# Combine stage after the experts: groups of unequal width, and the layer-norm shift moved from the Vector engine to GpSimd

A Trainium2 kernel in raw Bass, reviewed for correctness before it was run.

## The reference

~~~python
import numpy as np
import jax
import jax.numpy as jnp
def _softmax(x, axis=-1):
    return jax.nn.softmax(x, axis=axis)
def _gelu(x):
    return jax.nn.gelu(x, approximate=True)
def _silu(x):
    return jax.nn.silu(x)
def _sigmoid(x):
    return jax.nn.sigmoid(x)
def _layernorm(x, axis=-1, eps=1e-05):
    m = jnp.mean(x, axis=axis, keepdims=True)
    v = jnp.var(x, axis=axis, keepdims=True)
    return (x - m) / jnp.sqrt(v + eps)
def _scatter_add(tgt, idx, src, axis=0):
    return tgt.at[idx].add(src)
def _segment_sum(src, seg, n):
    return jax.ops.segment_sum(src, seg, n)
kernel_name = 'mk_sandwich_d1_jaxref_r8_c9979f'
def setup_inputs(seed: int=0):
    np.random.seed(seed)
    _w = jnp.asarray
    def _L0_attn_setup():
        import jax, jax.numpy as jnp
        import numpy as np
        D_MODEL = 128
        N_HEADS = 32
        D_INNER = 2 * D_MODEL
        HEADDIM = D_INNER // N_HEADS
        D_STATE = 128
        D_CONV = 4
        CONV_DIM = D_INNER + 2 * D_STATE
        D_IN_PROJ = 2 * D_INNER + 2 * D_STATE + N_HEADS
        D_FF = 512
        B, L = (2, 256)
        def layernorm(x, w, b, eps=1e-05):
            mu = jnp.mean(x, axis=-1, keepdims=True)
            var = jnp.mean(jnp.square(x - mu), axis=-1, keepdims=True)
            return (x - mu) * jax.lax.rsqrt(var + eps) * w + b
        def causal_conv1d(x, w, b):
            K = w.shape[1]
            xp = jnp.pad(x, ((0, 0), (K - 1, 0), (0, 0)))
            Ln = x.shape[1]
            y = b
            for k in range(K):
                y = y + xp[:, k:k + Ln, :] * w[:, k]
            return y
        def ssd_scan(xh, dt, Bm, Cm, A):
            dA = jnp.exp(dt * A)
            dBx = dt[..., None] * xh
            b, l, h, p = xh.shape
            n = Bm.shape[-1]
            def step(hst, inp):
                dA_t, dBx_t, B_t, C_t = inp
                hst = hst * dA_t[:, :, None, None] + dBx_t[..., None] * B_t[:, None, None, :]
                y = jnp.einsum('bhpn,bn->bhp', hst, C_t)
                return (hst, y)
            xs = (jnp.moveaxis(dA, 1, 0), jnp.moveaxis(dBx, 1, 0), jnp.moveaxis(Bm, 1, 0), jnp.moveaxis(Cm, 1, 0))
            h0 = jnp.zeros((b, h, p, n), dtype=xh.dtype)
            _, ys = jax.lax.scan(step, h0, xs)
            return jnp.moveaxis(ys, 0, 1)
        def mamba2_mixer(xn, in_proj_w, conv_w, conv_b, dt_bias, A_log, D_skip, rms_w, out_proj_w):
            zxbcdt = xn @ in_proj_w
            z = zxbcdt[..., :D_INNER]
            xBC = zxbcdt[..., D_INNER:D_INNER + CONV_DIM]
            dt = zxbcdt[..., D_INNER + CONV_DIM:]
            dt = jax.nn.softplus(dt + dt_bias)
            xBC = jax.nn.silu(causal_conv1d(xBC, conv_w, conv_b))
            x_ssm = xBC[..., :D_INNER]
            Bm = xBC[..., D_INNER:D_INNER + D_STATE]
            Cm = xBC[..., D_INNER + D_STATE:]
            A = -jnp.exp(A_log)
            xh = x_ssm.reshape(*x_ssm.shape[:-1], N_HEADS, HEADDIM)
            y = ssd_scan(xh, dt, Bm, Cm, A)
            y = y + D_skip[None, None, :, None] * xh
            y = y.reshape(*y.shape[:-2], D_INNER)
            y = y * jax.nn.silu(z)
            y = y * jax.lax.rsqrt(jnp.mean(jnp.square(y), axis=-1, keepdims=True) + 1e-05) * rms_w
            return y @ out_proj_w
        key = jax.random.key(seed)
        ks = jax.random.split(key, 12)
        s = 0.02
        dt = jnp.exp(jax.random.uniform(ks[1], (N_HEADS,)) * (np.log(0.1) - np.log(0.001)) + np.log(0.001))
        dt_bias = dt + jnp.log(-jnp.expm1(-dt))
        return {'x': jax.random.normal(ks[0], (B, L, D_MODEL), jnp.float32), 'ln_w': jnp.ones((D_MODEL,), jnp.float32), 'ln_b': jnp.zeros((D_MODEL,), jnp.float32), 'in_proj_w': jax.random.normal(ks[2], (D_MODEL, D_IN_PROJ), jnp.float32) * s, 'conv_w': jax.random.normal(ks[3], (CONV_DIM, D_CONV), jnp.float32) * 0.3, 'conv_b': jnp.zeros((CONV_DIM,), jnp.float32), 'dt_bias': dt_bias.astype(jnp.float32), 'A_log': jnp.log(jax.random.uniform(ks[4], (N_HEADS,), minval=1.0, maxval=16.0)).astype(jnp.float32), 'D_skip': jnp.ones((N_HEADS,), jnp.float32), 'rms_w': jnp.ones((D_INNER,), jnp.float32), 'out_proj_w': jax.random.normal(ks[5], (D_INNER, D_MODEL), jnp.float32) * s, 'mlp_w1': jax.random.normal(ks[6], (D_MODEL, D_FF), jnp.float32) * s, 'mlp_b1': jnp.zeros((D_FF,), jnp.float32), 'mlp_w2': jax.random.normal(ks[7], (D_FF, D_MODEL), jnp.float32) * s, 'mlp_b2': jnp.zeros((D_MODEL,), jnp.float32)}
    _L0_attn_in = _L0_attn_setup()
    def _L0_ffn_setup():
        import jax, jax.numpy as jnp
        import numpy as np
        import math
        E = 8
        K = 2
        CF = 1.2
        D = 128
        H = 512
        key = jax.random.key(seed)
        k0, k1, k2, k3 = jax.random.split(key, 4)
        B, T = (8, 256)
        x_btd = jax.random.normal(k0, (B, T, D), jnp.float32)
        Wr = jax.random.normal(k1, (D, E), jnp.float32) / np.sqrt(D)
        br = jnp.zeros((E,), jnp.float32)
        W1 = jax.random.normal(k2, (E, D, H), jnp.float32) / np.sqrt(D)
        b1 = jnp.zeros((E, H), jnp.float32)
        W2 = jax.random.normal(k3, (E, H, D), jnp.float32) / np.sqrt(H)
        b2 = jnp.zeros((E, D), jnp.float32)
        return dict(x_btd=x_btd, Wr=Wr, br=br, W1=W1, b1=b1, W2=W2, b2=b2)
    _L0_ffn_in = _L0_ffn_setup()
    _d = {'L0_attn_x': _L0_attn_in['x'], 'L0_attn_ln_w': _L0_attn_in['ln_w'], 'L0_attn_ln_b': _L0_attn_in['ln_b'], 'L0_attn_in_proj_w': _L0_attn_in['in_proj_w'], 'L0_attn_conv_w': _L0_attn_in['conv_w'], 'L0_attn_conv_b': _L0_attn_in['conv_b'], 'L0_attn_dt_bias': _L0_attn_in['dt_bias'], 'L0_attn_A_log': _L0_attn_in['A_log'], 'L0_attn_D_skip': _L0_attn_in['D_skip'], 'L0_attn_rms_w': _L0_attn_in['rms_w'], 'L0_attn_out_proj_w': _L0_attn_in['out_proj_w'], 'L0_attn_mlp_w1': _L0_attn_in['mlp_w1'], 'L0_attn_mlp_b1': _L0_attn_in['mlp_b1'], 'L0_attn_mlp_w2': _L0_attn_in['mlp_w2'], 'L0_attn_mlp_b2': _L0_attn_in['mlp_b2'], 'L0_ffn_Wr': _L0_ffn_in['Wr'], 'L0_ffn_br': _L0_ffn_in['br'], 'L0_ffn_W1': _L0_ffn_in['W1'], 'L0_ffn_b1': _L0_ffn_in['b1'], 'L0_ffn_W2': _L0_ffn_in['W2'], 'L0_ffn_b2': _L0_ffn_in['b2']}
    _x0 = _d['L0_attn_x']
    _d['L0_attn_x'] = jax.random.normal(jax.random.fold_in(jax.random.key(seed), 1), (8, 1024, 128), dtype=_x0.dtype)
    del _x0
    return _d
def reference(L0_attn_x, L0_attn_ln_w, L0_attn_ln_b, L0_attn_in_proj_w, L0_attn_conv_w, L0_attn_conv_b, L0_attn_dt_bias, L0_attn_A_log, L0_attn_D_skip, L0_attn_rms_w, L0_attn_out_proj_w, L0_attn_mlp_w1, L0_attn_mlp_b1, L0_attn_mlp_w2, L0_attn_mlp_b2, L0_ffn_Wr, L0_ffn_br, L0_ffn_W1, L0_ffn_b1, L0_ffn_W2, L0_ffn_b2):
    def _L0_attn_ref(x, ln_w, ln_b, in_proj_w, conv_w, conv_b, dt_bias, A_log, D_skip, rms_w, out_proj_w, mlp_w1, mlp_b1, mlp_w2, mlp_b2):
        import jax, jax.numpy as jnp
        import numpy as np
        D_MODEL = 128
        N_HEADS = 32
        D_INNER = 2 * D_MODEL
        HEADDIM = D_INNER // N_HEADS
        D_STATE = 128
        D_CONV = 4
        CONV_DIM = D_INNER + 2 * D_STATE
        D_IN_PROJ = 2 * D_INNER + 2 * D_STATE + N_HEADS
        D_FF = 512
        B, L = (2, 256)
        def layernorm(x, w, b, eps=1e-05):
            mu = jnp.mean(x, axis=-1, keepdims=True)
            var = jnp.mean(jnp.square(x - mu), axis=-1, keepdims=True)
            return (x - mu) * jax.lax.rsqrt(var + eps) * w + b
        def causal_conv1d(x, w, b):
            K = w.shape[1]
            xp = jnp.pad(x, ((0, 0), (K - 1, 0), (0, 0)))
            Ln = x.shape[1]
            y = b
            for k in range(K):
                y = y + xp[:, k:k + Ln, :] * w[:, k]
            return y
        def ssd_scan(xh, dt, Bm, Cm, A):
            dA = jnp.exp(dt * A)
            dBx = dt[..., None] * xh
            b, l, h, p = xh.shape
            n = Bm.shape[-1]
            def step(hst, inp):
                dA_t, dBx_t, B_t, C_t = inp
                hst = hst * dA_t[:, :, None, None] + dBx_t[..., None] * B_t[:, None, None, :]
                y = jnp.einsum('bhpn,bn->bhp', hst, C_t)
                return (hst, y)
            xs = (jnp.moveaxis(dA, 1, 0), jnp.moveaxis(dBx, 1, 0), jnp.moveaxis(Bm, 1, 0), jnp.moveaxis(Cm, 1, 0))
            h0 = jnp.zeros((b, h, p, n), dtype=xh.dtype)
            _, ys = jax.lax.scan(step, h0, xs)
            return jnp.moveaxis(ys, 0, 1)
        def mamba2_mixer(xn, in_proj_w, conv_w, conv_b, dt_bias, A_log, D_skip, rms_w, out_proj_w):
            zxbcdt = xn @ in_proj_w
            z = zxbcdt[..., :D_INNER]
            xBC = zxbcdt[..., D_INNER:D_INNER + CONV_DIM]
            dt = zxbcdt[..., D_INNER + CONV_DIM:]
            dt = jax.nn.softplus(dt + dt_bias)
            xBC = jax.nn.silu(causal_conv1d(xBC, conv_w, conv_b))
            x_ssm = xBC[..., :D_INNER]
            Bm = xBC[..., D_INNER:D_INNER + D_STATE]
            Cm = xBC[..., D_INNER + D_STATE:]
            A = -jnp.exp(A_log)
            xh = x_ssm.reshape(*x_ssm.shape[:-1], N_HEADS, HEADDIM)
            y = ssd_scan(xh, dt, Bm, Cm, A)
            y = y + D_skip[None, None, :, None] * xh
            y = y.reshape(*y.shape[:-2], D_INNER)
            y = y * jax.nn.silu(z)
            y = y * jax.lax.rsqrt(jnp.mean(jnp.square(y), axis=-1, keepdims=True) + 1e-05) * rms_w
            return y @ out_proj_w
        residual = x
        xn = layernorm(residual, ln_w, ln_b)
        y = mamba2_mixer(xn, in_proj_w, conv_w, conv_b, dt_bias, A_log, D_skip, rms_w, out_proj_w)
        out = y + residual
        h = layernorm(out, ln_w, ln_b)
        h = jax.nn.relu(h @ mlp_w1 + mlp_b1) @ mlp_w2 + mlp_b2
        return h + out
    def _L0_ffn_ref(x_btd, Wr, br, W1, b1, W2, b2):
        import jax, jax.numpy as jnp
        import numpy as np
        import math
        E = 8
        K = 2
        CF = 1.2
        D = 128
        H = 512
        B, T, Dm = x_btd.shape
        N = B * T
        x = x_btd.reshape(N, Dm)
        cap = int(math.ceil(CF * N / E))
        probs = jax.nn.softmax(x @ Wr + br, axis=-1)
        gates, ids = jax.lax.top_k(probs, K)
        flat_ids = ids.reshape(-1)
        flat_g = gates.reshape(-1)
        M = N * K
        order = jnp.lexsort((-flat_g, flat_ids))
        s_ids = flat_ids[order]
        s_tok = (order // K).astype(jnp.int32)
        s_g = flat_g[order]
        counts = jnp.bincount(flat_ids, length=E)
        starts = jnp.concatenate([jnp.zeros((1,), counts.dtype), jnp.cumsum(counts)[:-1]])
        rank = jnp.arange(M) - starts[s_ids]
        valid = rank < cap
        pos = jnp.where(valid, s_ids * cap + rank, E * cap)
        disp_tok = jnp.zeros((E * cap + 1,), jnp.int32).at[pos].set(s_tok)[:E * cap]
        disp_g = jnp.zeros((E * cap + 1,), x.dtype).at[pos].set(s_g)[:E * cap]
        xg = x[disp_tok].reshape(E, cap, Dm)
        h = jax.nn.silu(jnp.einsum('ecd,edh->ech', xg, W1) + b1[:, None, :])
        out = jnp.einsum('ech,ehd->ecd', h, W2) + b2[:, None, :]
        gated = out * disp_g.reshape(E, cap, 1)
        y = jnp.zeros((N, Dm), x.dtype).at[disp_tok].add(gated.reshape(E * cap, Dm))
        return y.reshape(B, T, Dm)
    x = L0_attn_x
    x = x + _layernorm(_L0_attn_ref(_layernorm(x, axis=-1), L0_attn_ln_w, L0_attn_ln_b, L0_attn_in_proj_w, L0_attn_conv_w, L0_attn_conv_b, L0_attn_dt_bias, L0_attn_A_log, L0_attn_D_skip, L0_attn_rms_w, L0_attn_out_proj_w, L0_attn_mlp_w1, L0_attn_mlp_b1, L0_attn_mlp_w2, L0_attn_mlp_b2), axis=-1)
    x = x + _layernorm(_L0_ffn_ref(_layernorm(x, axis=-1), L0_ffn_Wr, L0_ffn_br, L0_ffn_W1, L0_ffn_b1, L0_ffn_W2, L0_ffn_b2), axis=-1)
    return x
_drawn_inputs = setup_inputs
def setup_inputs(seed=0):
    import zlib
    import numpy as np
    out = dict(_drawn_inputs(seed))
    spreads = {'L0_attn_ln_w': (1.0, 0.2),
     'L0_attn_ln_b': (0.0, 0.1),
     'L0_attn_conv_b': (0.0, 0.1),
     'L0_attn_D_skip': (1.0, 0.2),
     'L0_attn_rms_w': (1.0, 0.2),
     'L0_attn_mlp_b1': (0.0, 0.1),
     'L0_attn_mlp_b2': (0.0, 0.1),
     'L0_ffn_br': (0.0, 0.1),
     'L0_ffn_b1': (0.0, 0.1),
     'L0_ffn_b2': (0.0, 0.1)}
    factors = {}
    for name, (base, spread) in spreads.items():
        noise = np.random.default_rng([zlib.crc32(name.encode()), seed]).standard_normal(out[name].shape)
        drawn = base * np.exp(spread * noise) if base else spread * noise
        out[name] = jnp.asarray(drawn.astype(out[name].dtype))
    for name, factor in factors.items():
        out[name] = (out[name] * factor).astype(out[name].dtype)
    return out
~~~

## The kernel before

This version passed the check below.

Parts that the change does not touch are left out, as marked.

~~~python
from contextlib import ExitStack
import concourse.bass as bass
from concourse import mybir
F32 = mybir.dt.float32
BF16 = mybir.dt.bfloat16
I32 = mybir.dt.int32
U32 = mybir.dt.uint32
ALU = mybir.AluOpType
ACT = mybir.ActivationFunctionType
AX = mybir.AxisListType
P = 128
SEQS, LEN, D = 8, 1024, 128
STEPS = LEN // P
TILES = SEQS * STEPS
TOKENS = SEQS * LEN
HEADS, HD, INNER, STATE = 32, 8, 256, 128
TAPS = 4
HALO = TAPS - 1
XBLK = HALO + P
CONV = INNER + 2 * STATE
CHUNK = 64
FF = 512
NF = FF // P
EPS = 1e-5
EXPERTS = 8
CAP = -(-12 * TOKENS // (10 * EXPERTS))
ROWS = 256
ESTEPS = -(-CAP // ROWS)
REGION = ESTEPS * ROWS
SLOTS = EXPERTS * REGION
COLS = SLOTS // P
FILLS = 2 * TOKENS // (8 * P)
ROWLEN = D + 2
STEEP = 2.0 ** 100
FAR = 65536.0
def need(eng, sem, t, back=0):
    value = t + 1 - back
    if not isinstance(value, int) or value > 0:
        eng.wait_ge(sem, value)
carrier = [None]
def need_apart(eng, sem, t, back=0):
    need(eng, sem, t, back)
    if not isinstance(t, int):
# ... lines 44 to 60 left out
def build(nc, x, ln_w, ln_b, in_proj_w, conv_w, conv_b, dt_bias, A_log, D_skip, rms_w, out_proj_w,
          mlp_w1, mlp_b1, mlp_w2, mlp_b2, Wr, br, W1, b1, W2, b2, out):
    table = nc.dram_tensor("token_rows", (TOKENS, ROWLEN), F32, kind="Internal").ap()
    choice = nc.dram_tensor("choice_rows", (2 * TOKENS, D), F32, kind="Internal").ap()
    decays = nc.dram_tensor("decay_rows", (2, P, TILES * HEADS), F32, kind="Internal").ap()
    with ExitStack() as ctx:
        ctx.enter_context(nc.allow_non_contiguous_dma(reason="columns of a few hundred biases, one element a partition"))
        def sb(name, shape, dt=F32):
            return ctx.enter_context(nc.sbuf_tensor(name, shape, dt))
        stage_sems = []
        carrier[0] = nc.alloc_semaphore(name="carrier")
        def sem(name):
            s = nc.alloc_semaphore(name=name)
# ... lines 74 to 86 left out
        filled = nc.alloc_semaphore(name="filled")
        spilled = nc.alloc_semaphore(name="spilled")
# ... lines 89 to 121 left out
        with ExitStack() as st:
            st.callback(stage_over)
            def sbt(name, shape, dt=F32):
                return st.enter_context(nc.sbuf_tensor(name, shape, dt))
            def pst(name, shape):
                return st.enter_context(nc.psum_tensor(name, shape, F32))
            ONACT = 2
            QUARTERS = STEPS // 2
            QT = TILES // QUARTERS
            QC = QT * HEADS
            LOADS, FIRST = 13, 5
            WARM = 9
# ... lines 134 to 196 left out
            def _(g_):
                g_.memset(ones[:, :], 1.0).then_inc(s_ones, 1)
                g_.memset(eps[:, :], EPS).then_inc(s_eps, 1)
                g_.memset(eps2[:, :], EPS * EPS).then_inc(s_eps, 1)
                g_.memset(zrow[:, :], 0.0).then_inc(s_zrow, 1)
# ... lines 202 to 204 left out
                g_.memset(causal[:, :], 1.0).then_inc(s_mask, 1)
                g_.memset(xT[:, 0:SEQS, 0:HALO], 0.0).then_inc(s_halo, 1)
                n = 6
                g_.wait_ge(s_mask, n)
                def keep(ap, base, step, chan, cmp=ALU.is_ge, fill=0.0):
                    nonlocal n
                    g_.affine_select(out=ap, in_=ap, compare_op=cmp, fill=fill, base=base,
                                     pattern=[[step, ap.shape[-1]]], channel_multiplier=chan).then_inc(s_mask, 1)
                    n += 1
                    g_.wait_ge(s_mask, n)
# ... lines 215 to 323 left out
            def _(a):
# ... lines 325 to 334 left out
                def root(g):
                    need(a, s_agg, g)
                    a.activation(sd2[:, group(g)], mv[:, group(g), 1], ACT.Sqrt, bias=eps2[:, 0:1], scale=1.0 + EPS).then_inc(s_root, 1)
                def apply(g):
                    need(a, s_sh, g)
# ... lines 340 to 358 left out
                def ln(q):
                    need(a, s_exp, q)
                    a.activation(flat(work, q), flat(work, q), ACT.Ln, bias=1.0).then_inc(s_ln, 1)
                def powers(q):
                    need(a, s_pc, q)
                    a.activation(flat(pre, q), pC[q], ACT.Exp, scale=-1.0).then_inc(s_pre, 1)
                    a.activation(flat(post, q), pC[q], ACT.Exp).then_inc(s_post, 1)
                for g in range(STEPS):
# ... lines 367 to 377 left out
                kept(QUARTERS - 2)
                a.activation(sd1[:, :], mv[:, :, 1], ACT.Sqrt, bias=eps[:, 0:1]).then_inc(s_root, 1)
                a.activation(expa[:, :], alog[:, :], ACT.Exp).then_inc(s_a, 1)
                exp(0)
# ... lines 382 to 395 left out
            def _(v):
# ... lines 397 to 406 left out
                def invert(g):
                    need(v, s_root, g)
                    v.reciprocal(scale2[:, group(g)], sd2[:, group(g)]).then_inc(s_sc, 1)
                def shift(g):
                    need(v, s_sc, g)
                    need(v, s_agg, g)
                    v.scalar_tensor_tensor(out=shift2[:, group(g)], in0=mv[:, group(g), 0], scalar=-1.0, in1=scale2[:, group(g)],
                                           op0=ALU.mult, op1=ALU.mult).then_inc(s_sh, 1)
                def biased(q):
                    need(v, s_back, q)
# ... lines 417 to 449 left out
                need(v, s_root, STEPS)
                v.reciprocal(rstd[:, :], sd1[:, :]).then_inc(s_all, 1)
                v.wait_ge(s_a, 1)
                v.tensor_scalar(aneg[:, :], expa[:, :], -1.0, None, ALU.mult).then_inc(s_neg, 1)
                biased(2)
                lesser(2)
                v.wait_ge(loaded, 16 * LOADS)
                for c in range(2):
                    v.tensor_scalar(w_out[:, c, :], wo[:, c, :], rmsw[:, c:c + 1], None, ALU.mult).then_inc(s_fold, 1)
                v.wait_ge(s_neg, 1)
                biased(3)
# ... lines 461 to 465 left out
        with ExitStack() as st:
            st.callback(stage_over)
            G2 = 2
            PAIRS = TILES // G2
            W = G2 * P
            WI = G2 * INNER
            BACK = SEQS // G2
            def sbt(name, shape, dt=F32):
                return st.enter_context(nc.sbuf_tensor(name, shape, dt))
            def pst(name, shape=[P, 512]):
                return st.enter_context(nc.psum_tensor(name, shape, F32))
# ... lines 477 to 529 left out
            def _(g):
                def carry_a(p):
# ... lines 532 to 534 left out
                    g.tensor_tensor(heads(sa[:, p % 3, :]), heads(mine(p)), spread(gapA, p), ALU.mult).then_inc(s_sa, 1)
                def scale(p):
                    need(g, s_xt, p)
                    need(g, s_py, p, 3)
# ... lines 539 to 639 left out
            def _(a):
                def first_tap(m):
                    def stage(p):
# ... lines 643 to 650 left out
                        a.activation(by_tile(cv[:, p % 2, m, :]), columns(m)[:, :, 0:P], ACT.Identity,
                                     bias=tap_b[:, m:m + 1], scale=tap_w[:, m, 0:1]).then_inc(s_tap[0][m], 1)
                    return stage
                def silu_b(p):
# ... lines 655 to 691 left out
            def _(v):
# ... lines 693 to 714 left out
                def add_b(p):
                    need(v, s_sb, p)
                    v.tensor_tensor(mine(p), sB[:, p % 2, :], pS[1][:, 0:WI], ALU.add).then_inc(s_st, 1)
                def scaled(p):
                    need(v, s_py, p)
                    need(v, s_y2, p, 2)
                    v.tensor_tensor(heads(y1[:, p % 2, :]), heads(pY[:, 0:WI]), spread(post, p), ALU.mult).then_inc(s_y1, 1)
                def extremes_of(p):
# ... lines 723 to 731 left out
                    if p == 15:
                        v.wait_ge(s_ext, 2)
                        v.reciprocal(inverse[:, :], extreme[:, 1:2]).then_inc(s_inv, 1)
                    if p == 16:
                        v.wait_ge(s_inv, 1)
# ... lines 737 to 742 left out
                v.wait_ge(s_all, 2)
                v.tensor_scalar(steep[0:1, :], farthest[0:1, :], STEEP, None, ALU.is_gt).then_inc(s_all, 1)
        is_steep = nc.values_load(steep[0:1, 0:1], min_val=0, max_val=1,
                                  skip_runtime_bounds_check_because="a comparison wrote it")
        with nc.If(is_steep > 0):
            with ExitStack() as st:
                st.callback(stage_over)
                def sbt(name, shape, dt=F32):
                    return st.enter_context(nc.sbuf_tensor(name, shape, dt))
                def pst(name, shape=[P, 512]):
                    return st.enter_context(nc.psum_tensor(name, shape, F32))
# ... lines 754 to 797 left out
                def _(pe):
                    pe.wait_ge(s_masks, 4)
                    with pe.Fori(0, TILES) as t:
# ... lines 801 to 823 left out
                        with pe.Fori(0, HEADS) as h:
# ... lines 825 to 828 left out
                            pe.matmul(pY[:, bass.ds(HD * h, HD)], wt[:, :], xd[:, bass.ds(HD * h, HD)],
                                      start=True, stop=True).then_inc(s_py, 1)
                        pe.matmul(pS[:, 0:INNER], cs[:, :], at_tile(state, t & (SEQS - 1)), start=True, stop=True).then_inc(s_pi, 1)
                        need(pe, s_xr, t)
                        need(pe, s_ya, t)
# ... lines 834 to 871 left out
                def _(v):
# ... lines 873 to 877 left out
                    with v.Fori(0, TILES) as t:
# ... lines 879 to 897 left out
                        with v.Fori(0, HEADS) as h:
                            v.tensor_scalar(ud[:, :], upto[:, :], da_t[:, bass.ds(h, 1)], None, ALU.mult).then_inc(s_ud, 1)
                            v.wait_ge(s_ed, HEADS * t + h + 1)
                            v.tensor_tensor(wt[:, :], ed[:, :], gram_[:, :], ALU.mult).then_inc(s_w, 1)
# ... lines 902 to 915 left out
        with ExitStack() as st:
            st.callback(stage_over)
            NB, G = 4, 2
            GROUPS, N = TILES // G, G * P
            def sbt(name, shape, dt=F32):
                return st.enter_context(nc.sbuf_tensor(name, shape, dt))
            def pst(name, shape=[P, 512]):
                return st.enter_context(nc.psum_tensor(name, shape, F32))
# ... lines 924 to 957 left out
            def _(sp):
                for k in range(2):
                    sp.dma_start(rows[:, bass.ds(SEQS * k, SEQS), 0:D], x_v[k]).then_inc(s_x[k], 16)
                with sp.Fori(1, STEPS // 2) as j:
                    for k in range(2):
# ... lines 963 to 968 left out
            def _(g_):
# ... lines 970 to 973 left out
                def add_x(g, m):
                    need_apart(g_, s_un, g)
                    g_.tensor_tensor(tiles(x1, g), rows[:, bass.ds(G * g, G), 0:D], un[:, m % NB], ALU.add).then_inc(s_x1, 1)
                def keep(g, m):
                    need_apart(g_, s_xl, g)
                    g_.tensor_copy(rows[:, bass.ds(G * g, G), 0:D], xl[:, m % NB]).then_inc(s_keep, 1)
                g_.tensor_tensor(mr[:, :], mean[:, :], rstd[:, :], ALU.mult).then_inc(s_extra, 1)
                g_.wait_ge(s_extra, 1)
                g_.tensor_scalar(minus_m[:, :], mr[:, :], -1.0, None, ALU.mult).then_inc(s_r, 1)
                skewed8(g_, [(0, residual_bias), (8, add_x), (11, keep)])
            @block.scalar
            def _(a):
                def root(n):
                    def stage(g, m):
                        k = m % NB
                        need(a, s_var[n], g)
                        need(a, s_rs[n], g, NB)
                        a.activation(sd[:, n, k], mv[:, n, k, :, 1], ACT.Sqrt, bias=eps[:, 0:1]).then_inc(s_sd[n], 1)
                    return stage
                def centre_x(g, m):
# ... lines 994 to 999 left out
                def turned(g, m):
                    need(a, s_pT, g)
                    need(a, s_ph, g, NB)
                    a.activation(hT[:, m % NB, :], pT[:, 0:N], ACT.Identity, bias=lnb[:, 0:1], scale=lnw[:, 0:1]).then_inc(s_hT, 1)
                def relus(g, m):
                    need(a, s_pm, g, NB)
# ... lines 1006 to 1011 left out
                def turned_xl(g, m):
                    need(a, s_px, g)
                    need(a, s_pl, g, NB)
                    a.activation(xlT[:, m % NB, :], pX[:, 0:N], ACT.Copy).then_inc(s_xlT, 1)
                a.activation(sd_y[:, :], ssq[:, :], ACT.Sqrt, bias=eps[:, 0:1], scale=1.0 / INNER).then_inc(s_extra2, 1)
                a.wait_ge(s_r, 2)
                skewed8(a, [(0, centre_x), (1, root(0)), (7, root(1)), (10, root(2)), (3, turned), (12, turned_xl), (4, relus)])
            @block.vector
            def _(v):
                def x1_of(g):
                    return lambda i: x1[:, bass.ds(G * g + i, 1), :].rearrange("p a d -> p (a d)")
                def statistics(n, of):
                    def stage(g, m):
                        need(v, s_rs[n], g, NB)
                        need(v, (s_h0, s_at, s_x1)[n], g)
                        for i in range(G):
                            ins = v.bn_stats(stats[:, n, m % NB, i, :], of(g, m % NB)(i))
                        ins.then_inc(s_st[n], 1)
                    return stage
                def moments(n):
                    def stage(g, m):
                        need_apart(v, s_st[n], g)
                        for i in range(G):
                            ins = v.bn_aggr(mv[:, n, m % NB, i, :], stats[:, n, m % NB, i, :])
                        ins.then_inc(s_var[n], 1)
                    return stage
                def normed(n, dst, src, k, done):
# ... lines 1039 to 1080 left out
                def invert(n):
                    def stage(g, m):
                        need(v, s_sd[n], g)
                        v.reciprocal(rs[:, n, m % NB], sd[:, n, m % NB]).then_inc(s_rs[n], 1)
                    return stage
                v.wait_ge(s_extra2, 1)
                v.reciprocal(root_y[:, :], sd_y[:, :]).then_inc(s_r, 1)
                v.wait_ge(s_r, 2)
                skewed8(v, [(6, mlp_out), (0, residual), (9, statistics(2, of_x1)), (6, statistics(1, of_at)),
# ... lines 1090 to 1129 left out
        with ExitStack() as st:
            st.callback(stage_over)
            def sbt(name, shape, dt=F32):
                return st.enter_context(nc.sbuf_tensor(name, shape, dt))
            def pst(name, shape=[P, 512]):
                return st.enter_context(nc.psum_tensor(name, shape, F32))
            E = EXPERTS
# ... lines 1137 to 1144 left out
            SET = 4
            SETS = 2 * TILES // SET
# ... lines 1147 to 1172 left out
            LOW = 7
            COARSE, FINE = 10, 4
            ROUNDS = COARSE + FINE
# ... lines 1176 to 1200 left out
            def _(g):
# ... lines 1202 to 1226 left out
                g.wait_ge(s_c, n + E)
                g.tensor_scalar(half_e[:, :], same_e[:, :], 0.5, None, ALU.mult).then_inc(s_half, 1)
                for i in range(ROUNDS):
                    for o in range(4):
                        g.memset(starts[:, i, o:o + 1], start_of[i][o])
                    g.memset(moves[:, i, 0:2], step[i])
                    ins = g.memset(moves[:, i, 2:4], -step[i])
                ins.then_inc(s_bits, 1)
            @block.sync
            def _(sp):
                rows_d = table.rearrange("(b s p) c -> s p b c", s=STEPS, p=P)
                sp.wait_ge(s_go, 2)
                for step in range(STEPS):
                    sp.dma_start(rows_d[step], rows[:, SEQS * step:SEQS * (step + 1), :]).then_inc(s_rows, 16)
                sp.wait_ge(s_rows, 16 * STEPS)
            @block.scalar
            def _(a):
                a.wait_ge(s_ex, 1)
                a.activation(pr[:, :, :], eq[:, :, :], ACT.Exp).then_inc(s_exp, 1)
                a.wait_ge(s_low_i, 1)
                a.activation(lo[:, :], lo_i[:, :], ACT.Copy, scale=2.0 ** -LOW).then_inc(s_lo, 1)
                def counted_above(i):
                    need(a, s_cand, i)
                    a.wait_ge(*((s_hi, 1) if i < COARSE else (s_fine, 1)))
                    src = hi if i < COARSE else fine
                    for o in range(2):
                        ins = a.activation(signs[:, o, :], src[:, :], ACT.Sign, bias=cand[:, 2 + o:3 + o], accum_out=cnt_a[:, o:o + 1])
                    ins.then_inc(s_cnt_a, 1)
                for i in range(ROUNDS):
                    counted_above(i)
                def low_digit(j, k):
                    i = 4 * j + k
                    need(a, s_mm, i, 4)
                    need(a, s_here, i)
                    a.activation(digits[:, k, :, 1, :], here[:, k], ACT.Identity, scale=own[:, 0:1]).then_inc(s_low, 1)
                sets(a, low_digit)
            @block.tensor
# ... lines 1264 to 1294 left out
            def _(v):
# ... lines 1296 to 1310 left out
                link(v.tensor_reduce(sm[:, :], pr[:, :, :], AX.X, ALU.add))
                link(v.reciprocal(mx[:, :], sm[:, :]))
                link(v.tensor_tensor(pr[:, :, :], pr[:, :, :], over_e(mx[:, :]), ALU.mult))
                best(pr[:, :, :], m1[:, :], f1[:, :, :], wm[:, :])
# ... lines 1315 to 1329 left out
                link(v.tensor_copy(gT[:, :], pG[:, :]))
                v.tensor_scalar(hi_i[:, :], gT[:, :].bitcast(I32), LOW, None, ALU.arith_shift_right).then_inc(s_v, 1)
                chain[0] += 1
                v.tensor_scalar(lo_i[:, :], gT[:, :].bitcast(I32), (1 << LOW) - 1, None, ALU.bitwise_and).then_inc(s_low_i, 1)
                v.wait_ge(s_v, chain[0])
                v.tensor_copy(hi[:, :], hi_i[:, :]).then_inc(s_hi, 1)
# ... lines 1336 to 1380 left out
                t = found[:, 0:1]
                v.tensor_scalar(above[:, :], fine[:, :], t, None, ALU.is_gt).then_inc(s_v, 1)
                chain[0] += 1
                link(v.tensor_scalar(same[:, :], fine[:, :], t, None, ALU.is_equal))
                v.tensor_tensor_scan(scg[:, :], full[:, :], above[:, :], 0.0, ALU.mult, ALU.add).then_inc(s_v, 1)
                chain[0] += 1
# ... lines 1387 to 1406 left out
                for c, f in enumerate((f1, f2)):
                    link(v.tensor_tensor(w[:, :, :], f[:, :, :], gates[:, :, :], ALU.mult))
                    link(v.tensor_reduce(mx[:, :], w[:, :, :], AX.X, ALU.add))
                    link(v.tensor_scalar(slot[:, :], mx[:, :], FAR, None, ALU.add))
                    link(v.tensor_scalar(part_i[:, :], slot[:, :], P - 1, None, ALU.bitwise_and))
                    link(v.tensor_copy(lane_of[:, TILES * c:TILES * (c + 1), :], part_i[:, :].unsqueeze(2).broadcast_to([P, TILES, 2])))
                    link(v.tensor_scalar(part_i[:, :], slot[:, :], 7, None, ALU.logical_shift_right))
                    link(v.tensor_copy(col_of[:, TILES * c:TILES * (c + 1), :], part_i[:, :].unsqueeze(2).broadcast_to([P, TILES, 2])))
                def mark(j, k):
# ... lines 1416 to 1425 left out
                link(v.scalar_tensor_tensor(out=vals[:, :], in0=acc[:, 0, :], scalar=float(P), in1=acc[:, 1, :],
                                            op0=ALU.mult, op1=ALU.add))
                link(v.tensor_scalar(vals[:, :], vals[:, :], -float(P), None, ALU.add))
                link(v.tensor_scalar(vacant[:, :], acc[:, 0, :], 0.0, FAR + P, ALU.is_equal, ALU.mult))
                link(v.tensor_scalar(is_other[:, :], vals[:, :], float(TOKENS), None, ALU.is_ge))
                link(v.tensor_scalar(is_first[:, :], is_other[:, :], -1.0, 1.0, ALU.mult, ALU.add))
                link(v.tensor_tensor(acc[:, 1, :], vals[:, :], vacant[:, :], ALU.add))
                link(v.tensor_copy(choice_of[:, :], acc[:, 1, :]))
                link(v.scalar_tensor_tensor(out=vals[:, :], in0=is_other[:, :], scalar=-float(TOKENS), in1=vals[:, :],
                                            op0=ALU.mult, op1=ALU.add))
                link(v.tensor_scalar(vals[:, :], vals[:, :], 0.0, None, ALU.max))
                link(v.tensor_copy(token_of[:, :], vals[:, :]))
        with ExitStack() as st:
# ... lines 1439 to 1441 left out
                sizes += (2, 4, 4) if e == 0 else (4, 4, 2) if e == EXPERTS - 1 else (4, 3, 3)
            TOTAL = len(sizes)
            STEP = TOTAL // EXPERTS
            starts = [sum(sizes[:n]) for n in range(TOTAL + 1)]
            assert starts[TOTAL] == COLS
            WIDE = 4
            RING = 8
            LAG = 5
            NR = EXPERTS * NF + EXPERTS
            def sbt(name, shape, dt=F32):
                return st.enter_context(nc.sbuf_tensor(name, shape, dt))
            def pst(name, shape=[P, 512]):
                return st.enter_context(nc.psum_tensor(name, shape, F32))
            xg = arena2[:, 0:RING * WIDE * ROWLEN].rearrange("p (k i c) -> p k i c", k=RING, c=ROWLEN)
            yo = arena3[:, 0:RING * WIDE * D].rearrange("p (k i d) -> p k i d", k=RING, d=D)
            g1, g2, gate = (sbt("e_" + n, [P, RING, WIDE]) for n in ("g1", "g2", "gate"))
            xgT = sbt("e_xgT", [P, 3, WIDE * P])
            hb = sbt("e_h", [P, 2, NF, WIDE * P])
            oT = sbt("e_oT", [P, 2, WIDE * P])
            we1 = sbt("e_w1", [P, 2, FF])
            we2 = sbt("e_w2", [P, 2, NF, D])
            brows = sbt("e_brows", [NR, P])
            bcols = sbt("e_bcols", [P, NR])
            CG = 4
            GROUPS = TILES // CG
            ys = arena3[:, :].rearrange("p (g v d) -> p g v d", v=CG, d=D)
            yb = arena2[:, 0:TILES * D].rearrange("p (g v d) -> p g v d", v=CG, d=D)
            c_st = sbt("c_stats", [P, 2, CG, 6])
            c_mv = sbt("c_mv", [P, GROUPS, CG, 2])
            c_rs = sbt("c_rs", [P, GROUPS, CG])
            c_sd = sbt("c_sd", [P, GROUPS, CG])
            c_sh = sbt("c_shift", [P, GROUPS, CG])
            s_in = [sem(f"c_in{g}") for g in range(GROUPS)]
            (s_ys2, s_st, s_var, s_sd, s_rs, s_sh, s_yna, s_ot, s_out) = (
                sem("c_" + n) for n in ("ys", "st", "var", "sd", "rs", "shift", "yna", "ot", "out"))
            first_v = choice[0:TOKENS].rearrange("(u v s p) d -> s u p v d", v=CG, s=STEPS, p=P)
            other_v = choice[TOKENS:2 * TOKENS].rearrange("(u v s p) d -> s u p v d", v=CG, s=STEPS, p=P)
            out_v = out.rearrange("(u v) (s p) d -> s u p v d", v=CG, p=P)
            def part(v_, g):
                return v_[g // 2, g % 2]
            def in_turn(steps, stages):
                for i in range(steps + max(lag for lag, _ in stages)):
                    for lag, stage in stages:
                        if 0 <= i - lag < steps:
                            stage(i - lag)
            pT = [pst("e_pT0"), pst("e_pT1")]
            pH = [pst(f"e_pH{c}") for c in range(NF)]
            pO, pB = pst("e_pO"), pst("e_pB")
            s_we = [sem("e_we0"), sem("e_we1")]
            s_xg = [sem(f"e_xg{k}") for k in range(RING)]
            s_scat = [sem(f"e_scat{k}") for k in range(RING)]
            (s_rows, s_turned, s_bias, s_g1, s_g2, s_gate, s_pt, s_xgT, s_ph, s_h, s_po, s_o, s_pb, s_yo) = (
                sem("e_" + n) for n in ("rows", "turned", "bias", "g1", "g2", "gate", "pt", "xgT", "ph", "h", "po", "o", "pb", "yo"))
            block = st.enter_context(nc.Block())
            def staged(stages):
                in_turn(TOTAL, stages)
            def expert(n):
                return n // STEP
            def columns(n):
                return slice(starts[n], starts[n + 1])
            def blocks_upto(n):
                return sum(sizes[m] for m in range(n % RING, n + 1, RING))
            def arrived(eng, n):
                eng.wait_ge(s_xg[n % RING], 16 * blocks_upto(n))
            def weights(eng, n):
                eng.wait_ge(s_we[expert(n) % 2], 32 * (expert(n) // 2 + 1))
            @block.sync
            def _(sp):
                sp.dma_start(brows[0:EXPERTS * NF, :], b1.rearrange("e (c p) -> (e c) p", p=P)).then_inc(s_rows, 16)
                sp.dma_start(brows[EXPERTS * NF:NR, :], b2).then_inc(s_rows, 16)
                for e in range(EXPERTS):
                    if e >= 2:
                        need(sp, s_po, STEP * (e - 1) - 1)
                    sp.dma_start(we1[:, e % 2, :], W1[e]).then_inc(s_we[e % 2], 16)
                    sp.dma_start(we2[:, e % 2], W2[e].rearrange("(c p) d -> p c d", p=P)).then_inc(s_we[e % 2], 16)
                for n in range(TOTAL - RING, TOTAL):
                    sp.wait_ge(s_scat[n % RING], 16 * blocks_upto(n))
                def load(g):
                    sp.dma_start(ys[:, g], part(first_v, g)).then_inc(s_in[g], 16)
                    sp.dma_start(yb[:, g], part(other_v, g)).then_inc(s_in[g], 16)
                def store(g):
                    need(sp, s_ot, g)
                    sp.dma_start(part(out_v, g), ys[:, g]).then_inc(s_out, 16)
                in_turn(GROUPS, [(0, load), (8, store)])
                sp.wait_ge(s_out, 16 * GROUPS)
            @block.gpsimd
            def _(g):
                def fetch(n):
                    need(g, s_pt, n, RING)
                    need(g, s_g1, n, RING)
                    need(g, s_g2, n, RING)
                    for i in range(sizes[n]):
                        c = starts[n] + i
                        g.indirect_dma_start(xg[:, n % RING, i, :], None, table,
                                             bass.IndirectOffsetOnAxis(ap=token_of[:, c:c + 1], axis=0),
                                             bounds_check=TOKENS - 1, oob_is_err=False).then_inc(s_xg[n % RING], 16)
                def leave(n):
                    need(g, s_yo, n)
                    for i in range(sizes[n]):
                        c = starts[n] + i
                        g.indirect_dma_start(choice, bass.IndirectOffsetOnAxis(ap=choice_of[:, c:c + 1], axis=0),
                                             yo[:, n % RING, i, :], None, bounds_check=2 * TOKENS - 1,
                                             oob_is_err=False).then_inc(s_scat[n % RING], 16)
                g.wait_ge(filled, 16 * FILLS)
                staged([(0, fetch), (LAG, leave)])
                def both(n):
                    g.wait_ge(s_in[n], 32)
                    g.tensor_tensor(ys[:, n], ys[:, n], yb[:, n], ALU.add).then_inc(s_ys2, 1)
                in_turn(GROUPS, [(0, both)])
            @block.tensor
            def _(pe):
                def turn(n):
                    arrived(pe, n)
                    need(pe, s_xgT, n, 2)
                    for i in range(sizes[n]):
                        ins = pe.transpose(pT[n % 2][:, P * i:P * (i + 1)], xg[:, n % RING, i, 0:D], ident[:, :])
                    ins.then_inc(s_pt, 1)
                def up(n):
                    weights(pe, n)
                    need(pe, s_xgT, n)
                    w = P * sizes[n]
                    for c in range(NF):
                        need(pe, s_h, NF * n + c, NF)
                        pe.matmul(pH[c][:, 0:w], we1[:, expert(n) % 2, P * c:P * (c + 1)], xgT[:, n % 3, 0:w],
                                  start=True, stop=True).then_inc(s_ph, 1)
                def down(n):
                    need(pe, s_h, NF * n + NF - 1)
                    need(pe, s_o, n, 1)
                    w = P * sizes[n]
                    for c in range(NF):
                        ins = pe.matmul(pO[:, 0:w], we2[:, expert(n) % 2, c, :], hb[:, n % 2, c, 0:w],
                                        start=(c == 0), stop=(c == NF - 1))
                    ins.then_inc(s_po, 1)
# ... lines 1575 to 1581 left out
                pe.transpose(pB[:, 0:NR], brows[:, :], ident[0:NR, 0:NR]).then_inc(s_turned, 1)
                pe.wait_ge(s_bias, 1)
                staged([(2, up), (3, down), (4, back), (0, turn)])
            @block.scalar
            def _(a):
                def silus(n):
                    need(a, s_po, n, 2)
                    w = P * sizes[n]
                    for c in range(NF):
                        f = NF * expert(n) + c
                        need(a, s_ph, NF * n + c)
                        a.activation(hb[:, n % 2, c, 0:w], pH[c][:, 0:w], ACT.Silu, bias=bcols[:, f:f + 1]).then_inc(s_h, 1)
                def outs(n):
                    need(a, s_po, n)
                    need(a, s_pb, n, 2)
                    w = P * sizes[n]
                    f = EXPERTS * NF + expert(n)
                    a.activation(oT[:, n % 2, 0:w], pO[:, 0:w], ACT.Identity, bias=bcols[:, f:f + 1]).then_inc(s_o, 1)
                a.wait_ge(s_turned, 1)
                a.activation(bcols[:, :], pB[:, 0:NR], ACT.Copy).then_inc(s_bias, 1)
                a.wait_ge(s_bias, 1)
                staged([(2, silus), (3, outs)])
                def rooted(g):
                    need(a, s_var, g)
                    a.activation(c_sd[:, g, :], c_mv[:, g, :, 1], ACT.Sqrt, bias=eps[:, 0:1]).then_inc(s_sd, 1)
                def normal(g):
                    need(a, s_sh, g)
                    for i in range(CG):
                        ins = a.activation(ys[:, g, i, :], ys[:, g, i, :], ACT.Identity, bias=c_sh[:, g, i:i + 1], scale=c_rs[:, g, i:i + 1])
                    ins.then_inc(s_yna, 1)
                in_turn(GROUPS, [(0, rooted), (1, normal)])
            @block.vector
            def _(v):
                def gates_of(n):
                    k, w = n % RING, sizes[n]
                    arrived(v, n)
                    need(v, s_yo, n, RING)
                    v.tensor_tensor(g1[:, k, 0:w], xg[:, k, 0:w, D], is_first[:, columns(n)], ALU.mult).then_inc(s_g1, 1)
                    v.tensor_tensor(g2[:, k, 0:w], xg[:, k, 0:w, D + 1], is_other[:, columns(n)], ALU.mult).then_inc(s_g2, 1)
                    need(v, s_g1, n)
                    need(v, s_g2, n)
                    v.tensor_tensor(gate[:, k, 0:w], g1[:, k, 0:w], g2[:, k, 0:w], ALU.add).then_inc(s_gate, 1)
                def fetched(n):
                    need(v, s_pt, n)
                    need(v, s_ph, NF * n + NF - 1, 3 * NF)
                    v.tensor_copy(xgT[:, n % 3, 0:P * sizes[n]], pT[n % 2][:, 0:P * sizes[n]]).then_inc(s_xgT, 1)
                def results(n):
                    k, w = n % RING, sizes[n]
                    need(v, s_pb, n)
                    if n >= RING:
                        v.wait_ge(s_scat[k], 16 * blocks_upto(n - RING))
                    need(v, s_gate, n)
                    v.tensor_tensor(yo[:, k, 0:w, :], pB[:, 0:P * w].rearrange("p (i d) -> p i d", d=D),
                                    gate[:, k, 0:w].unsqueeze(2).broadcast_to([P, w, D]), ALU.mult).then_inc(s_yo, 1)
                staged([(4, results), (0, fetched), (0, gates_of)])
                def moments(g):
                    need(v, s_var, g, 2)
                    need(v, s_ys2, g)
                    for i in range(CG):
                        ins = v.bn_stats(c_st[:, g % 2, i, :], ys[:, g, i, :])
                    ins.then_inc(s_st, 1)
                def combined(g):
                    need(v, s_st, g)
                    for i in range(CG):
                        ins = v.bn_aggr(c_mv[:, g, i, :], c_st[:, g % 2, i, :])
                    ins.then_inc(s_var, 1)
                def inverse(g):
                    need(v, s_sd, g)
                    v.reciprocal(c_rs[:, g, :], c_sd[:, g, :]).then_inc(s_rs, 1)
                    need(v, s_rs, g)
                    v.scalar_tensor_tensor(out=c_sh[:, g, :], in0=c_mv[:, g, :, 0], scalar=-1.0, in1=c_rs[:, g, :],
                                           op0=ALU.mult, op1=ALU.mult).then_inc(s_sh, 1)
                def add_x1(g):
                    need(v, s_yna, g)
                    v.tensor_tensor(ys[:, g], ys[:, g], x1[:, CG * g:CG * (g + 1), :], ALU.add).then_inc(s_ot, 1)
                in_turn(GROUPS, [(0, moments), (1, inverse), (0, combined), (2, add_x1)])
_INS = ['L0_attn_x', 'L0_attn_ln_w', 'L0_attn_ln_b', 'L0_attn_in_proj_w', 'L0_attn_conv_w', 'L0_attn_conv_b',
        'L0_attn_dt_bias', 'L0_attn_A_log', 'L0_attn_D_skip', 'L0_attn_rms_w', 'L0_attn_out_proj_w', 'L0_attn_mlp_w1',
        'L0_attn_mlp_b1', 'L0_attn_mlp_w2', 'L0_attn_mlp_b2', 'L0_ffn_Wr', 'L0_ffn_br', 'L0_ffn_W1', 'L0_ffn_b1',
        'L0_ffn_W2', 'L0_ffn_b2']
def kernel(**inputs):
    import numpy as _np
    import concourse.bacc as _bacc
    from concourse import mybir as _mybir
    from concourse.bass_utils import run_bass_kernel_spmd as _run
    nc = _bacc.Bacc("TRN2", target_bir_lowering=False, num_devices=1)
    arrays, args = {}, []
    for name in _INS:
        a = _np.ascontiguousarray(inputs[name])
        arrays[f"in_{name}_dram"] = a
        args.append(nc.dram_tensor(f"in_{name}_dram", a.shape, _mybir.dt.from_np(a.dtype), kind="ExternalInput").ap())
    args.append(nc.dram_tensor("out_0_dram", (SEQS, LEN, D), F32, kind="ExternalOutput").ap())
    build(nc, *args)
    r = _run(nc, [arrays], core_ids=[0])
    return r.results[0]["out_0_dram"]
~~~

## The change

The final stage adds the two expert results of each token, normalises the sum, adds the residual and stores it. The change cuts its 64 tiles into 14 groups of four followed by groups of 2, 2, 2, 1 and 1, so that less work is left after the last load. It also takes the shift `-mean * rstd` off the Vector engine. GpSimd computes `c_nm = -mean` while ScalarE takes the square root, then multiplies by `c_rs` once the reciprocal is ready.

~~~diff
--- before.py
+++ after.py
@@ -1462,24 +1462,31 @@
             we2 = sbt("e_w2", [P, 2, NF, D])
             brows = sbt("e_brows", [NR, P])
             bcols = sbt("e_bcols", [P, NR])
             CG = 4
-            GROUPS = TILES // CG
-            ys = arena3[:, :].rearrange("p (g v d) -> p g v d", v=CG, d=D)
-            yb = arena2[:, 0:TILES * D].rearrange("p (g v d) -> p g v d", v=CG, d=D)
+            widths = [CG] * 14 + [2, 2, 2, 1, 1]
+            GROUPS = len(widths)
+            first_tile = [sum(widths[:g]) for g in range(GROUPS + 1)]
+            assert first_tile[GROUPS] == TILES
+            ys = arena3[:, :].rearrange("p (t d) -> p t d", d=D)
+            yb = arena2[:, 0:TILES * D].rearrange("p (t d) -> p t d", d=D)
             c_st = sbt("c_stats", [P, 2, CG, 6])
             c_mv = sbt("c_mv", [P, GROUPS, CG, 2])
             c_rs = sbt("c_rs", [P, GROUPS, CG])
             c_sd = sbt("c_sd", [P, GROUPS, CG])
             c_sh = sbt("c_shift", [P, GROUPS, CG])
+            c_nm = sbt("c_minus", [P, GROUPS, CG])
             s_in = [sem(f"c_in{g}") for g in range(GROUPS)]
-            (s_ys2, s_st, s_var, s_sd, s_rs, s_sh, s_yna, s_ot, s_out) = (
-                sem("c_" + n) for n in ("ys", "st", "var", "sd", "rs", "shift", "yna", "ot", "out"))
-            first_v = choice[0:TOKENS].rearrange("(u v s p) d -> s u p v d", v=CG, s=STEPS, p=P)
-            other_v = choice[TOKENS:2 * TOKENS].rearrange("(u v s p) d -> s u p v d", v=CG, s=STEPS, p=P)
-            out_v = out.rearrange("(u v) (s p) d -> s u p v d", v=CG, p=P)
+            (s_ys2, s_st, s_var, s_nm, s_sd, s_rs, s_sh, s_yna, s_ot, s_out) = (
+                sem("c_" + n) for n in ("ys", "st", "var", "minus", "sd", "rs", "shift", "yna", "ot", "out"))
+            first_v = choice[0:TOKENS].rearrange("(b s p) d -> s p b d", s=STEPS, p=P)
+            other_v = choice[TOKENS:2 * TOKENS].rearrange("(b s p) d -> s p b d", s=STEPS, p=P)
+            out_v = out.rearrange("b (s p) d -> s p b d", p=P)
+            def of_group(g):
+                return slice(first_tile[g], first_tile[g + 1])
             def part(v_, g):
-                return v_[g // 2, g % 2]
+                step, b = divmod(first_tile[g], SEQS)
+                return v_[step][:, b:b + widths[g], :]
             def in_turn(steps, stages):
                 for i in range(steps + max(lag for lag, _ in stages)):
                     for lag, stage in stages:
                         if 0 <= i - lag < steps:
@@ -1516,13 +1523,13 @@
                     sp.dma_start(we2[:, e % 2], W2[e].rearrange("(c p) d -> p c d", p=P)).then_inc(s_we[e % 2], 16)
                 for n in range(TOTAL - RING, TOTAL):
                     sp.wait_ge(s_scat[n % RING], 16 * blocks_upto(n))
                 def load(g):
-                    sp.dma_start(ys[:, g], part(first_v, g)).then_inc(s_in[g], 16)
-                    sp.dma_start(yb[:, g], part(other_v, g)).then_inc(s_in[g], 16)
+                    sp.dma_start(ys[:, of_group(g)], part(first_v, g)).then_inc(s_in[g], 16)
+                    sp.dma_start(yb[:, of_group(g)], part(other_v, g)).then_inc(s_in[g], 16)
                 def store(g):
                     need(sp, s_ot, g)
-                    sp.dma_start(part(out_v, g), ys[:, g]).then_inc(s_out, 16)
+                    sp.dma_start(part(out_v, g), ys[:, of_group(g)]).then_inc(s_out, 16)
                 in_turn(GROUPS, [(0, load), (8, store)])
                 sp.wait_ge(s_out, 16 * GROUPS)
             @block.gpsimd
             def _(g):
@@ -1545,10 +1552,17 @@
                 g.wait_ge(filled, 16 * FILLS)
                 staged([(0, fetch), (LAG, leave)])
                 def both(n):
                     g.wait_ge(s_in[n], 32)
-                    g.tensor_tensor(ys[:, n], ys[:, n], yb[:, n], ALU.add).then_inc(s_ys2, 1)
-                in_turn(GROUPS, [(0, both)])
+                    g.tensor_tensor(ys[:, of_group(n)], ys[:, of_group(n)], yb[:, of_group(n)], ALU.add).then_inc(s_ys2, 1)
+                def minus_mean(n):
+                    need(g, s_var, n)
+                    g.tensor_scalar(c_nm[:, n, 0:widths[n]], c_mv[:, n, 0:widths[n], 0], -1.0, None, ALU.mult).then_inc(s_nm, 1)
+                def shift(n):
+                    need(g, s_nm, n)
+                    need(g, s_rs, n)
+                    g.tensor_tensor(c_sh[:, n, 0:widths[n]], c_nm[:, n, 0:widths[n]], c_rs[:, n, 0:widths[n]], ALU.mult).then_inc(s_sh, 1)
+                in_turn(GROUPS, [(0, both), (1, minus_mean), (1, shift)])
             @block.tensor
             def _(pe):
                 def turn(n):
                     arrived(pe, n)
@@ -1602,13 +1616,15 @@
                 a.wait_ge(s_bias, 1)
                 staged([(2, silus), (3, outs)])
                 def rooted(g):
                     need(a, s_var, g)
-                    a.activation(c_sd[:, g, :], c_mv[:, g, :, 1], ACT.Sqrt, bias=eps[:, 0:1]).then_inc(s_sd, 1)
+                    w = widths[g]
+                    a.activation(c_sd[:, g, 0:w], c_mv[:, g, 0:w, 1], ACT.Sqrt, bias=eps[:, 0:1]).then_inc(s_sd, 1)
                 def normal(g):
                     need(a, s_sh, g)
-                    for i in range(CG):
-                        ins = a.activation(ys[:, g, i, :], ys[:, g, i, :], ACT.Identity, bias=c_sh[:, g, i:i + 1], scale=c_rs[:, g, i:i + 1])
+                    for i in range(widths[g]):
+                        t = first_tile[g] + i
+                        ins = a.activation(ys[:, t, :], ys[:, t, :], ACT.Identity, bias=c_sh[:, g, i:i + 1], scale=c_rs[:, g, i:i + 1])
                     ins.then_inc(s_yna, 1)
                 in_turn(GROUPS, [(0, rooted), (1, normal)])
             @block.vector
             def _(v):
@@ -1636,25 +1652,22 @@
                 staged([(4, results), (0, fetched), (0, gates_of)])
                 def moments(g):
                     need(v, s_var, g, 2)
                     need(v, s_ys2, g)
-                    for i in range(CG):
-                        ins = v.bn_stats(c_st[:, g % 2, i, :], ys[:, g, i, :])
+                    for i in range(widths[g]):
+                        ins = v.bn_stats(c_st[:, g % 2, i, :], ys[:, first_tile[g] + i, :])
                     ins.then_inc(s_st, 1)
                 def combined(g):
                     need(v, s_st, g)
-                    for i in range(CG):
+                    for i in range(widths[g]):
                         ins = v.bn_aggr(c_mv[:, g, i, :], c_st[:, g % 2, i, :])
                     ins.then_inc(s_var, 1)
                 def inverse(g):
                     need(v, s_sd, g)
-                    v.reciprocal(c_rs[:, g, :], c_sd[:, g, :]).then_inc(s_rs, 1)
-                    need(v, s_rs, g)
-                    v.scalar_tensor_tensor(out=c_sh[:, g, :], in0=c_mv[:, g, :, 0], scalar=-1.0, in1=c_rs[:, g, :],
-                                           op0=ALU.mult, op1=ALU.mult).then_inc(s_sh, 1)
+                    v.reciprocal(c_rs[:, g, 0:widths[g]], c_sd[:, g, 0:widths[g]]).then_inc(s_rs, 1)
                 def add_x1(g):
                     need(v, s_yna, g)
-                    v.tensor_tensor(ys[:, g], ys[:, g], x1[:, CG * g:CG * (g + 1), :], ALU.add).then_inc(s_ot, 1)
+                    v.tensor_tensor(ys[:, of_group(g)], ys[:, of_group(g)], x1[:, of_group(g), :], ALU.add).then_inc(s_ot, 1)
                 in_turn(GROUPS, [(0, moments), (1, inverse), (0, combined), (2, add_x1)])
 _INS = ['L0_attn_x', 'L0_attn_ln_w', 'L0_attn_ln_b', 'L0_attn_in_proj_w', 'L0_attn_conv_w', 'L0_attn_conv_b',
         'L0_attn_dt_bias', 'L0_attn_A_log', 'L0_attn_D_skip', 'L0_attn_rms_w', 'L0_attn_out_proj_w', 'L0_attn_mlp_w1',
         'L0_attn_mlp_b1', 'L0_attn_mlp_w2', 'L0_attn_mlp_b2', 'L0_ffn_Wr', 'L0_ffn_br', 'L0_ffn_W1', 'L0_ffn_b1',
~~~

## The check

The check is the build for the chip, then a run in the instruction-level simulator with its race detector on. The run must end, and the outputs must be finite and agree with the reference within bounds. The ways it can end:

A. it passes
B. a data race: two accesses to the same memory (SBUF, PSUM or DRAM) that nothing orders, a PSUM bank conflict among them
C. a semaphore race: a wait that different increments can meet, or an increment or clear that is not ordered with a wait and can change what the wait sees
D. deadlock or hang: instructions wait on each other for ever, whether the build finds the cycle, the simulator stops, or the run times out
E. NaN or inf turns up in an output or on the way
F. wrong values: finite, but they differ from the reference by more than the check allows
G. a read of memory that was never written or still holds another tile's data, or an access out of bounds
H. the build refuses the kernel: no space, an operand or instruction that the hardware rules do not allow, or a check of the builder such as low-precision accumulation
I. the chip stops the program with an error

## The review, before the run

**Group geometry.** `widths` sums to 56 + 8 = 64, which the assert confirms, and GROUPS is 19. First tiles are 0, 4, …, 56, 58, 60, 62, 63. `part` uses `divmod(first_tile[g], SEQS)`. The fours start at b = 0 or 4, and the tail groups sit in step 7 at b = 0, 2, 4, 6, 7. No group crosses a step, so `b:b + widths[g]` never passes 8.

**Layout.** The old view took s = g // 2, u = g % 2 and b = 4u + v, so its tile was 8s + b. The new `"(b s p) d -> s p b d"` gives the same tile number. It also matches `rows_d` and the `x1` order. Both DMA sides are [128, w, 128], including w = 1.

**Order of the shift, the place that deserves the least trust.** `c_sh` changes writer.
- `minus_mean(n)` waits for `s_var` ≥ n+1, which the last `bn_aggr` of group n raises.
- `shift(n)` waits for its own `s_nm` ≥ n+1 and for the Vector engine's `s_rs` ≥ n+1. The GpSimd read after write on `c_nm` is therefore guarded.
- ScalarE's `normal` waits only for `s_sh` but also reads `c_rs`. GpSimd waited for `s_rs` before the instruction that raises `s_sh`, so the reciprocal is ordered transitively.
- The in-place write of `ys` follows the `bn_stats` reads through `s_st`, `s_var`, `s_sd`, `s_rs` and `s_sh`.
- `c_nm`, `c_rs`, `c_sd` and `c_sh` have a place per group and are never reused. Dropping the Vector engine's own wait on `s_rs` is safe because it no longer reads `c_rs`.

**Deadlock.** GpSimd trip i runs `both(i)`, `minus_mean(i-1)`, `shift(i-1)`. The Vector engine's trip i runs `moments(i)`, `inverse(i-1)`, `combined(i)`, `add_x1(i-2)`.
- `shift(i-1)` needs `inverse(i-1)`, which follows `moments(i)`, which needs `both(i)`. GpSimd has already issued `both(i)`.
- `both(i+1)` waits behind `shift(i-1)`, which needs only Vector trip i up to `inverse`.
- `add_x1(i-2)` needs `normal(i-2)`, which needs `shift(i-2)` from GpSimd trip i-1 and `inverse(i-2)` from Vector trip i-1.
- `rooted(i-1)` sits behind `normal(i-3)`, which is older still.
- On the sync queue `store(0)` comes after `load(8)`, while group 0 needs loads only through group 2.
- The drain trips 19 and 20 finish groups 17 and 18 with the same relations.

**Counts.** Each of `s_ys2`, `s_st`, `s_var`, `s_nm`, `s_sd`, `s_rs`, `s_sh`, `s_yna` and `s_ot` rises once per group, 19 in all, from one engine. Each `s_in[g]` gets two DMAs of 16 and is awaited at the full 32. `s_out` is awaited only at 16 × 19, its full total.

**Reuse.** `c_st[:, g % 2]` is guarded by `need(v, s_var, g, 2)`, so `combined(g-2)` has finished. The first loads into `arena2` and `arena3` still follow every `s_scat` wait, and the bytes covered are unchanged.

**Uninitialised reads.** Narrow groups leave columns w to 3 unwritten. Every reader stops at `widths[g]`: `bn_aggr`, Sqrt, the reciprocal, both GpSimd instructions and the per-tile bias and scale.

**Legality and space.** GpSimd touches only SBUF here. `tensor_scalar` with -1.0 and `None` is already used on that engine for `minus_m`. The stage's SBUF tensors grow by 544 bytes per partition in all. Four more semaphores bring this stage to 61. The left-out allocator and `stage_over` are the only unseen risk, and that risk is small. A tensor and a semaphore that share a name already occurred with `c_rs`, `c_sd` and `c_shift`.

**Numerics.** `(-mean) * rstd` is the same fp32 product as before, and group width does not enter the per-tile statistics.

Chances: A 93%, B 2%, C 1%, D 1%, E 0.5%, F 1%, G 0.5%, H 1%, I 0%.

Forecast: A

## The result

The version passed the check. It also gave the right result on a Trainium2 chip.

## An earlier try

An earlier version of this change deadlocked:

~~~text
DeadlockException: Deadlock detected!
simulate(): machine quiescent with 29 timeline(s) still parked — deadlock:
  core 0 I-10622: parked on SemWait { wait: SyncWait { sync_type: semaphore, id: 130, ant_name: Some("c_ot"), wait_mode: sem_ge_imm, wait_value: Some(1), wait_reg: None }, receive_overhead_ns: 0 }
  core 0 I-11241: parked on SemWait { wait: SyncWait { sync_type: semaphore, id: 127, ant_name: Some("c_rs"), wait_mode: sem_ge_imm, wait_value: Some(1), wait_reg: None }, receive_overhead_ns: 35 }
  core 0 I-11243: parked on DeviceAcquire { device: Engine { engine: Pool, component: WAIT_STAGE }, role: OTHER, parts: DeviceParts { mask: 65535, mode: 0 } }
  core 0 I-11245: parked on DeviceAcquire { device: Engine { engine: Pool, component: WAIT_STAGE }, role: OTHER, parts: DeviceParts { mask: 65535, mode: 0 } }
  core 0 I-11247: parked on DeviceAcquire { device: Engine { engine: Pool, component: WAIT_STAGE }, role: OTHER, parts: DeviceParts { mask: 65535, mode: 0 } }
  core 0 I-12297: parked on SemWait { wait: SyncWait { sync_type: semaphore, id: 124, ant_name: Some("c_var"), wait_mode: sem_ge_imm, wait_value: Some(2), wait_reg: None }, receive_overhead_ns: 8 }
[cut]
~~~

From that version to this one:

~~~diff
--- before.py
+++ after.py
@@ -1555,19 +1555,19 @@
                     g.wait_ge(s_in[n], 32)
                     g.tensor_tensor(ys[:, of_group(n)], ys[:, of_group(n)], yb[:, of_group(n)], ALU.add).then_inc(s_ys2, 1)
                 def minus_mean(n):
                     need(g, s_var, n)
                     g.tensor_scalar(c_nm[:, n, 0:widths[n]], c_mv[:, n, 0:widths[n], 0], -1.0, None, ALU.mult).then_inc(s_nm, 1)
                 def shift(n):
                     need(g, s_nm, n)
                     need(g, s_rs, n)
                     g.tensor_tensor(c_sh[:, n, 0:widths[n]], c_nm[:, n, 0:widths[n]], c_rs[:, n, 0:widths[n]], ALU.mult).then_inc(s_sh, 1)
-                in_turn(GROUPS, [(1, shift), (0, both), (0, minus_mean)])
+                in_turn(GROUPS, [(0, both), (1, minus_mean), (1, shift)])
             @block.tensor
             def _(pe):
                 def turn(n):
                     arrived(pe, n)
                     need(pe, s_xgT, n, 2)
                     for i in range(sizes[n]):
                         ins = pe.transpose(pT[n % 2][:, P * i:P * (i + 1)], xg[:, n % RING, i, 0:D], ident[:, :])
                     ins.then_inc(s_pt, 1)
                 def up(n):
~~~

## Which parts matter

Each of these was run through the same check:

- the change without its part at lines 1520 to 1550 (from `sp.dma_start(ys[:, g], part(first_v, g)).then_inc(s_in[g], 16)`) of the kernel before: was refused by the build ("AssertionError: in_.size() = 65536, out.size() = 16384 in_.shape = (128, 4, 128), out.shape = (128, 128) /   line 1515, in build: @block.sync /   line 1532, in _: in_turn(GROUPS, [(0, load), (8, store)])")
- the change without its part at lines 1645 to 1656 (from `for i in range(CG):`) of the kernel before: was refused by the build ("AssertionError: tensor_tensor free size mismatch: AP[0] has 128 elements per partition, AP[2] has 512 elements per partition /   line 1629, in build: @block.vector /   line 1673, in _: in_turn(GROUPS, [(0, moments), (1, inverse), (0, combined), (2, add_x1)])")

## Why

**The GpSimd stage order is what the change depends on, and the earlier try agrees with it.** `in_turn` issues the stages of one trip in list order. The final list `[(0, both), (1, minus_mean), (1, shift)]` gives trip 1 on GpSimd as `both(1)`, `minus_mean(0)`, `shift(0)`. Vector trip 1 is `moments(1)`, `inverse(0)`, `combined(1)`.

`moments(1)` waits with `need(v, s_ys2, g)` for 2, which `both(1)` raises without waiting on the Vector engine's trip 1. Then `inverse(0)` raises `s_rs` to 1 and `shift(0)` can run. The same holds for every trip i from 1 to 18: `both(i)` precedes `shift(i-1)`, and `moments(i)` precedes `inverse(i-1)`.

**The earlier try broke exactly this.** Its list was `[(1, shift), (0, both), (0, minus_mean)]`.
- On GpSimd in trip 1, `shift(0)` comes first and `both(1)` comes after it.
- On the Vector engine in trip 1, `moments(1)` comes first and `inverse(0)` comes after it.

So `shift(0)` waits for `s_rs` ≥ 1 from `inverse(0)`. That sits behind `moments(1)`, which waits for `s_ys2` ≥ 2 from `both(1)`. That sits behind `shift(0)`, and the circle closes.

The tool text fits. One wait is parked on `c_rs` with value 1, which only `shift(0)` asks for. Others are parked on `c_ot` with value 1, which is `store(0)`, and on `c_var` with value 2. The Vector engine's wait on `c_ys` (`s_ys2` in the code) is not among the printed lines; that link comes from the code.

The step to this version also moved `minus_mean` from lag 0 to lag 1. No run separates the two moves. By the code the cycle needs, on GpSimd's side, only `shift` ahead of `both`, so moving `minus_mean` alone would leave it (not run).

**The operands of the shift.**
- `c_mv` reaches GpSimd through `need(g, s_var, n)`.
- `c_nm` reaches the product through `need(g, s_nm, n)`.
- `c_rs` reaches it through `need(g, s_rs, n)`.

ScalarE's `normal` also reads `c_rs` but waits only with `need(a, s_sh, g)`. It is covered because `s_sh` is raised by an instruction issued after GpSimd's wait on `s_rs`. Dropping that wait would leave the reciprocal unordered with GpSimd's read (not run).

**In-place `ys`.** ScalarE overwrites tiles that `bn_stats` reads. The chain `s_st`, `s_var`, `s_sd`, `s_rs`, `s_sh` puts the reads first. `c_st` has two places, and `need(v, s_var, g, 2)` asks for s_var ≥ g-1, so `combined(g-2)` is done.

**Widths.** 14 × 4 + 2 + 2 + 2 + 1 + 1 = 64, and the groups start at b = 0 or 4, then 0, 2, 4, 6, 7 in the last step. `part` therefore never slices past 8. A width list that straddled a step would ask for a slice past 8 (not run). Readers of the per-group columns stop at `widths[g]`, so unwritten columns are not touched.

**The pieces must move together.** Without the sync queue's part the build stops with "in_.size() = 65536, out.size() = 16384", because `ys[:, g]` now means one tile. Without the Vector part it stops with "AP[0] has 128 elements per partition, AP[2] has 512 elements per partition". These two runs test shapes and say nothing about order.

Whether the unequal groups or the move to GpSimd save time is not settled by anything shown.

## On a chip

The version gave the right result on a Trainium2 chip, so correctness there rests on that run; one run does not cover every timing. The Trainium skill's "GPSIMD Engine Reference" warns that consecutive Pool instructions are no barrier between its cores. By the code `c_nm` is read on the partitions where it was written and behind `s_nm`, so that hazard does not arise here.

## The review in hindsight

The forecast was right, and the deciding step was the deadlock trace. It wrote out GpSimd's trip as "`both(i)`, `minus_mean(i-1)`, `shift(i-1)`" beside the Vector engine's. It then said that `shift(i-1)` needs `inverse(i-1)`, "which follows `moments(i)`, which needs `both(i)`. GpSimd has already issued `both(i)`." By the code, that last sentence is what does not hold in the earlier try that hung.

The named place of least trust, the order of the shift, was also the right one. The data ordering through `s_var`, `s_nm`, `s_rs` and `s_sh` was traced in full, including the transitive cover of `c_rs` for ScalarE.

There is no real flaw. The review could have added that the safety rests on the position of `both` in one list. In the earlier try, with `shift` first in its list, every semaphore count is the same and the kernel hangs. Counting increments against waits, which the review also did, cannot tell those two versions apart. The claim about the drain trips was stated without being counted out, but it holds: GpSimd's trip 19 runs `minus_mean(18)` and `shift(18)`, whose inputs `c_mv` and `c_rs` the Vector engine produces in trips 18 and 19.

## What to carry to other kernels

When a stage moves from one engine to another inside software-pipelined loops, write one steady trip of each engine side by side in issue order. Check that no wait stands ahead of the instruction that lets the other engine reach the matching increment. Balanced increment counts do not show this: the earlier try and this version differ only in the order and lag of one stage list, and one hangs. When a tile view changes its indexing, every user has to change with it; here the build caught the two left-out parts by their sizes.
